# A change to a kernel

A Trainium2 kernel in raw Bass. Each change is traced through the code before it is run; then its result is given, and at the end why.

## The inputs

From the reference program:

~~~python
kernel_name = 'mk_prb_d1_jaxref_r8_c2dca7'
_drawn_inputs = setup_inputs
def setup_inputs(seed: int=0):
    np.random.seed(seed)
    _w = jnp.asarray
    def _L0_attn_setup():
        import math
        import jax, jax.numpy as jnp
        import numpy as np
        B, S, D, H = (1, 256, 256, 16)
        HD = D // H
        SCALE = HD ** (-0.5)
        EPS = 1e-05
        def _layernorm(y, w, b):
            mu = jnp.mean(y, -1, keepdims=True)
            var = jnp.mean((y - mu) ** 2, -1, keepdims=True)
            return (y - mu) * jax.lax.rsqrt(var + EPS) * w + b
        key = jax.random.key(seed)
        ks = jax.random.split(key, 8)
        std = D ** (-0.5)
        return {'x': jax.random.normal(ks[0], (B, S, D), jnp.float32), 'wq': jax.random.normal(ks[1], (D, D), jnp.float32) * std, 'wk': jax.random.normal(ks[2], (D, D), jnp.float32) * std, 'wv': jax.random.normal(ks[3], (D, D), jnp.float32) * std, 'wg': jax.random.normal(ks[4], (D, D), jnp.float32) * std, 'wo': jax.random.normal(ks[5], (D, D), jnp.float32) * std, 'ln_w': jnp.ones((D,), jnp.float32), 'ln_b': jnp.zeros((D,), jnp.float32)}
    _L0_attn_in = _L0_attn_setup()
    def _L0_ffn_setup():
        import jax, jax.numpy as jnp
        import numpy as np
        B, S, H = (1, 64, 256)
        I = 192
        E = 32
        K = 4
        SCALE = 1.8
        key = jax.random.key(seed)
        ks = jax.random.split(key, 9)
        init = lambda k, shape: jax.random.normal(k, shape, jnp.float32) * (1.0 / np.sqrt(shape[-1]))
        return {'x': jax.random.normal(ks[0], (B, S, H), jnp.float32), 'router_w': init(ks[1], (E, H)), 'router_b': jnp.zeros((E,), jnp.float32), 'gate_w': init(ks[2], (E, I, H)), 'up_w': init(ks[3], (E, I, H)), 'down_w': init(ks[4], (E, H, I)), 'shared_gate_w': init(ks[5], (I, H)), 'shared_up_w': init(ks[6], (I, H)), 'shared_down_w': init(ks[7], (H, I))}
    _L0_ffn_in = _L0_ffn_setup()
    _d = {'L0_attn_x': _L0_attn_in['x'], 'L0_attn_wq': _L0_attn_in['wq'], 'L0_attn_wk': _L0_attn_in['wk'], 'L0_attn_wv': _L0_attn_in['wv'], 'L0_attn_wg': _L0_attn_in['wg'], 'L0_attn_wo': _L0_attn_in['wo'], 'L0_attn_ln_w': _L0_attn_in['ln_w'], 'L0_attn_ln_b': _L0_attn_in['ln_b'], 'L0_ffn_router_w': _L0_ffn_in['router_w'], 'L0_ffn_router_b': _L0_ffn_in['router_b'], 'L0_ffn_gate_w': _L0_ffn_in['gate_w'], 'L0_ffn_up_w': _L0_ffn_in['up_w'], 'L0_ffn_down_w': _L0_ffn_in['down_w'], 'L0_ffn_shared_gate_w': _L0_ffn_in['shared_gate_w'], 'L0_ffn_shared_up_w': _L0_ffn_in['shared_up_w'], 'L0_ffn_shared_down_w': _L0_ffn_in['shared_down_w']}
    _x0 = _d['L0_attn_x']
    _d['L0_attn_x'] = jax.random.normal(jax.random.fold_in(jax.random.key(seed), 1), (2, 512, 256), dtype=_x0.dtype)
    del _x0
    return _d
def setup_inputs(seed=0):
    import zlib
    import numpy as np
    out = dict(_drawn_inputs(seed))
    spreads = {'L0_attn_ln_w': (1.0, 0.2), 'L0_attn_ln_b': (0.0, 0.1), 'L0_ffn_router_b': (0.0, 0.1)}
    factors = {}
    for name, (base, spread) in spreads.items():
        noise = np.random.default_rng([zlib.crc32(name.encode()), seed]).standard_normal(out[name].shape)
        drawn = base * np.exp(spread * noise) if base else spread * noise
        out[name] = jnp.asarray(drawn.astype(out[name].dtype))
    for name, factor in factors.items():
        out[name] = (out[name] * factor).astype(out[name].dtype)
    return out
~~~

## The kernel

This version passes the check below. Parts that the changes do not touch are left out, as marked.

~~~python
from contextlib import ExitStack
import numpy as np
import concourse.bass as bass
from concourse import mybir
F32 = mybir.dt.float32
BF16 = mybir.dt.bfloat16
U32 = mybir.dt.uint32
I32 = mybir.dt.int32
ALU = mybir.AluOpType
ACT = mybir.ActivationFunctionType
AX_X = mybir.AxisListType.X
P = 128
BATCH, SEQ, D = 2, 512, 256
TOK = BATCH * SEQ
NT = TOK // P
CPB = SEQ // P
KT = D // P
# ... lines 18 to 21 left out
E, TOPK, I = 32, 4, 192
I2 = I - P
RSCALE = 1.8
ROWS = TOK * TOPK
NA = NT * TOPK
# ... lines 27 to 38 left out
STATIC_O = 4
MAX_O = (TOPK * (TOK - P) // SUB) // SUBS
NB = E + MAX_O
O_BASE = (6, 9, 12, 14)
RING = 8
# ... lines 44 to 49 stand in the diff
CT = 32
C_ID = 0
C_BM = C_ID + P
C_QD = C_BM + P
C_KD = C_QD + KT * P
C_GC = C_KD + H
C_PM = C_GC + KT
# ... lines 57 to 63 stand in the diff
def head_of_slot(s):
    r, g, par = s // 4, s // 2 % 2, s % 2
    return HG * g + 2 * r + par
def constants():
    gammas = (1.0 - np.exp(np.linspace(np.log(1 / 32), np.log(1 / 64), H)).astype(np.float32)).astype(np.float64)
# ... lines 69 to 72 left out
    for g in range(KT):
        row_gamma = gammas[HG * g + i // HD]
        c[:, C_QD + g * P:C_QD + (g + 1) * P] = SCALE * row_gamma[:, None] ** (i[None, :] + 1)
        c[:, C_GC + g] = row_gamma ** P
    c[:, C_KD:C_KD + H] = gammas[None, :] ** (P - 1 - i[:, None])
    for par in range(2):
        c[:, C_PM + par] = i // HD % 2 == par
# ... lines 80 to 85 stand in the diff
    c[:, C_ED:C_ED + E] = E * P - P - P * e[None, :]
    dist = i[None, :] - i[:, None]
    decay = np.zeros((P, H, P))
    for s in range(H):
# ... lines 90 to 109 left out
SENT = [sum(k % YRING == w for k in range(len(SEQ_Y))) for w in range(YRING)]
X_ORDER = [b for b in SEQ_X if b[0] == "O" or b[1] % 2 == 0]
X_AT = {b: k for k, b in enumerate(X_ORDER)}
def build(nc, x, consts, decay, w_router, w_qkvg, w_out, lnwb, rbias, w_exp, w_ovf2, w_shared, xn_rows, xnt_rows, y_rows, out):
    with ExitStack() as ctx:
        def sb(name, shape, dt=F32):
            return ctx.enter_context(nc.sbuf_tensor(name, shape, dt))
        def sem(name):
            return ctx.enter_context(nc.semaphore(name))
# ... lines 119 to 124 left out
        def early(*shape, dt=F32):
            n = int(np.prod(shape)) * mybir.dt.size(dt) // 4
            ap = arena[:, used[0]:used[0] + n]
            used[0] += n
            assert used[0] <= arena.shape[1]
            if dt != F32:
                ap = ap.bitcast(dt)
            if len(shape) == 2:
                ap = ap.rearrange("p (a b) -> p a b", a=shape[0])
            return ap
# ... lines 135 to 137 left out
        cst = sb("cst", [P, C_END])
        rw = sb("rw", [P, NA])
        codes = sb("codes", [P, NB, 2], U32)
        eid_row = sb("eid_row", [1, P + 1], I32)
        xnT = early(KT, TOK)
        wqkvg = early(KT, 4 * D)
# ... lines 144 to 149 stand in the diff
        ex = early(NT, TOPK)
        exs = early(NT)
        chosen = early(NA, E, dt=BF16)
        mask = early(NT, E, dt=BF16)
        lt_bf = early(P, dt=BF16)
        iota_bf = early(P, dt=BF16)
# ... lines 156 to 164 left out
        slot_k = early(NA)
        slot_i = early(NA, dt=U32)
        blk_i = early(NA, dt=U32)
        pos_i = early(NA, dt=U32)
        blk_f = early(NA)
        pos_f = early(NA)
        inv = early(2 * NB)
        unused = early(NB)
        code_f = early(NB)
# ... lines 174 to 176 left out
        qk = early(2, 4 * P)
# ... lines 178 to 184 left out
        qeo = early(2, 2 * KT * P)
        qd = early(2, KT * P)
# ... lines 187 to 213 left out
        pos_hot = xg_mem[:, :].bitcast(BF16).rearrange("p (a b) -> p a b", a=NA)
        xb_mem = sb("xb_mem", [P, 5 * KT * P])
        xbT = xb_mem[:, 0:4 * KT * P].rearrange("p (a b) -> p a b", a=2)
        xbO = xb_mem[:, 4 * KT * P:5 * KT * P]
        y_mem = sb("y_mem", [P, YRING * D])
        ysb = y_mem[:, :].rearrange("p (a b) -> p a b", a=YRING)
# ... lines 220 to 225 stand in the diff
        hA = h_mem[:, 4 * P:8 * P].rearrange("p (a b) -> p a b", a=4)
        hC = h_mem[:, 8 * P:10 * P].rearrange("p (a b) -> p a b", a=2)
        silO = h_mem[:, 12 * P:12 * P + I]
        hO = h_mem[:, 12 * P + I:12 * P + 2 * I]
# ... lines 230 to 238 left out
        back = w_early[:, 0:NA * D].rearrange("p (t k d) -> p t k d", t=NT, k=TOPK)
        bank = [ctx.enter_context(nc.psum_tensor(f"bank{i}", [P, 512], F32)) for i in range(8)]
        ps_tr, ps_qk, ps_vg, ps_sg, ps_s0, ps_s1, ps_y, ps_po = bank
        ps_s = [ps_s0, ps_s1, ps_sg, ps_tr]
        ps_f = [ps_s0, ps_y, ps_po, ps_y]
        ps_xt, ps_gu, ps_dn, ps_og, ps_ot = [ps_qk, ps_vg], [ps_s0, ps_s1], [ps_sg, ps_tr], ps_y, ps_po
        ps_sa, ps_sc = ps_xt, ps_gu
        ident = cst[:, C_ID:C_ID + P]
        x_in = [sem(f"x_in{i}") for i in range(NT // 2)]
        c_in = sem("c_in")
        r_in = sem("r_in")
# ... lines 250 to 253 left out
        dve_step = sem("dve_step")
# ... lines 255 to 258 left out
        xnT_ps = sem("xnT_ps")
        xnT_sb = sem("xnT_sb")
        lg_ps = sem("lg_ps")
        lg_sb = sem("lg_sb")
# ... lines 263 to 268 stand in the diff
        ytok_sb = sem("ytok_sb")
        mo_sb = sem("mo_sb")
        nm_sb = sem("nm_sb")
        vg_ps = sem("vg_ps")
# ... lines 273 to 305 left out
        hot_sb = sem("hot_sb")
# ... lines 307 to 346 left out
        wtd_sb = sem("wtd_sb")
        tot_sb = [sem(f"tot_sb{i}") for i in range(NT)]
        block = ctx.enter_context(nc.Block())
        x_v = x.rearrange("b (t p) d -> p (b t) d", p=P)
# ... lines 351 to 356 stand in the diff
        def landed_with(p):
            return p // BATCH_IN * BATCH_IN + BATCH_IN - 1 if p < EARLY else p
        def later_rounds(eng, body):
            eng.wait_ge(eid_sb, 1)
# ... lines 361 to 369 left out
        def _(sp):
            def tokens_in(u):
                s = slice(2 * u, 2 * u + 2)
# ... lines 373 to 382 left out
            for half in range(2):
                s = slice(half * NT // 2, (half + 1) * NT // 2)
                sp.wait_ge(xn_done, (half + 1) * NT // 2)
                sp.dma_start(xn_rows.rearrange("(t p) d -> p t d", p=P)[:, s, :], xn[:, s, :]).then_inc(xn_out, 16)
            sp.wait_ge(xnT_sb, NT // 2)
            sp.dma_start(xnt_rows, xnT[:, :, :].rearrange("p g n -> p (g n)")).then_inc(xnt_out, 16)
# ... lines 389 to 426 left out
            for t in TOTAL_ORDER:
                sp.wait_ge(tot_sb[t], sum(n == t for pair in DVE_PARTS for n, _, _ in pair) + (t in POOL_TILES))
# ... lines 429 to 431 left out
        def _(act):
            act.dma_start(cst[:, :], consts).then_inc(c_in, 16)
            act.wait_ge(ones_sb, 1)
            nc.scalar.activation(zT[:, 0:1], ones_bf[:, 0:1], ACT.Silu)
            act.dma_start(wr[:, :, :], w_router).then_inc(r_in, 16)
            act.dma_start(rb[:, :], rbias.partition_broadcast(P)).then_inc(r_in, 16)
            def take_features(u):
                act.wait_ge(xnT_ps, u + 1)
                nc.scalar.copy(xnT[:, :, 2 * u * P:2 * (u + 1) * P],
# ... lines 441 to 447 stand in the diff
                if t >= 3:
                    act.wait_ge(z_sb, t - 2)
                nc.scalar.activation(gate[:, t % 3, :], ps_vg[:, D:2 * D], ACT.Silu).then_inc(vg_sb, 1)
            def take_transposed(t):
                act.wait_ge(trb_ps, t + 1)
                nc.scalar.copy(zT[:, :], ps_po[:, D:2 * D]).then_inc(trb_sb, 1)
            def take_outputs(t):
                act.wait_ge(y_ps, t + 1)
                nc.scalar.copy(yT[:, :], ps_y[:, 0:D]).then_inc(yt_sb, 1)
            def take_output_tokens(t):
                act.wait_ge(yt_ps, t + 1)
                nc.scalar.copy(ytok[:, t % 2, :], ps_y[:, D:2 * D]).then_inc(ytok_sb, 1)
            def normalise_output(t):
# ... lines 461 to 463 left out
                nc.scalar.activation(yn[:, t % 2, :], ytok[:, t % 2, :], ACT.Identity, scale=yrstd[:, t % 2:t % 2 + 1],
                                     bias=shift_y[:, t % 2:t % 2 + 1]).then_inc(yn_sb, 1)
            def take_pair_tokens(p):
                act.wait_ge(xt_ps, X_AT["P", 2 * p] + 1)
                need(act, gu_ps, 2 * (p - 1))
                nc.scalar.copy(xbT[:, p % 2, :], ps_xt[p % 2][:, :]).then_inc(xt_sb, 1)
            def take_overflow_tokens(j):
                act.wait_ge(xt_ps, X_AT["O", j] + 1)
                nc.scalar.copy(xbO, ps_ot[:, 0:KT * P]).then_inc(xt_sb, 1)
            def gate_unit(n):
                act.wait_ge(gu_ps, n + 1)
                gu, c = ps_gu[n % 2], slice(2 * P, 3 * P)
# ... lines 476 to 480 left out
            def take_overflow_hidden():
                return nc.scalar.copy(hTO, ps_ot[:, KT * P:2 * KT * P])
            def copy_weights(i, j):
                e = act.value_load(eid_row[0:1, bass.ds(i, 1)], min_val=0, max_val=E - 1)
                return nc.scalar.copy(o_mem[:, j * OW:j * OW + XW], w_mem[:, bass.ds(e * EW, XW)])
# ... lines 486 to 520 left out
                    act.wait_ge(og_ps, O_BASE.index(s - 1) + 1)
                    gate_overflow(osil_sb)
            take_features(0)
            take_queries_keys(0)
            take_values_gate(0)
# ... lines 526 to 531 stand in the diff
                    take_pair_tokens(0)
                if t == 0:
                    take_features(1)
# ... lines 535 to 549 stand in the diff
            for s in range(PAIRS + 1):
                expert_step(s)
                if s == 1:
                    take_transposed(NT - 1)
            def later(q):
                act.wait_ge(l_xt, q + 1)
                nc.scalar.copy(xbO, ps_ot[:, 0:KT * P]).then_inc(l_xb, 1)
# ... lines 557 to 570 left out
            for n in POOL_TILES:
                act.wait_ge(back_in[n], 16)
                for k in range(TOPK):
                    a = n * TOPK + k
                    nc.scalar.activation(back[:, n, k, :], back[:, n, k, :], ACT.Copy,
                                         scale=rw[:, a:a + 1]).then_inc(wtd_sb, 1)
        @block.gpsimd
        def _(pool):
            steps = [0]
            def step(ins):
# ... lines 581 to 595 stand in the diff
                step(nc.gpsimd.tensor_tensor(yrstd[:, s], yvar[:, :], minus_half[:, 0:1], ALU.pow))
                step(nc.gpsimd.tensor_scalar(ynewton[:, :], yrstd[:, s], yrstd[:, s], yhalf[:, :], ALU.mult, ALU.mult))
                step(nc.gpsimd.tensor_scalar(yrstd[:, s], ynewton[:, :], 1.5, yrstd[:, s], ALU.add, ALU.mult))
                nc.gpsimd.tensor_scalar(shift_y[:, s], yrstd[:, s], ymv[:, 0:1], -1.0, ALU.mult, ALU.mult
                                        ).then_inc(nm_sb, 1)
            def gate_output(t):
# ... lines 602 to 604 left out
                step(nc.gpsimd.tensor_tensor(z1[:, :], yn[:, t % 2, :], lnw[:, :], ALU.mult))
                step(nc.gpsimd.tensor_tensor(z1[:, :], z1[:, :], lnb[:, :], ALU.add))
                pool.wait_ge(vg_sb, 2 * (t + 1))
                nc.gpsimd.tensor_tensor(z[:, t % 2, :], z1[:, :], gate[:, t % 3, :], ALU.mult).then_inc(z_sb, 1)
# ... lines 609 to 629 left out
            def spread_values(t):
# ... lines 631 to 633 left out
                for par in range(2):
                    nc.gpsimd.tensor_copy(
                        vz[:, t % 2, :].rearrange("p (h c) -> p h c", c=2 * CT)[:, :, par * 3 * HD:par * 3 * HD + HD],
                        v[:, t % 2, :].rearrange("p (h d) -> p h d", d=2 * HD)[:, :, par * HD:(par + 1) * HD]
# ... lines 638 to 643 left out
            token_scale(0, slice(0, 2))
            nc.gpsimd.memset(ones_e[:, :], 1.0)
            step(nc.gpsimd.memset(vz[:, :, :], 0.0))
            token_scale(1, slice(2, NT))
# ... lines 648 to 658 stand in the diff
                    spread_values(t + 1)
                if t >= 1:
                    gate_output(t - 1)
                if t >= T_INVERT:
                    for k in range(3 * (t - T_INVERT), min(3 * (t - T_INVERT) + 3, RING)):
# ... lines 664 to 685 left out
            for i, n in enumerate(POOL_TILES):
                pool.wait_ge(sadd_sb, n + 1)
                for k in range(TOPK):
                    pool.wait_ge(wtd_sb, TOPK * i + k + 1)
                    ins = nc.gpsimd.tensor_tensor(x_sb[:, n, :], x_sb[:, n, :], back[:, n, k, :], ALU.add)
                    if k < TOPK - 1:
                        step(ins)
                    else:
                        ins.then_inc(tot_sb[n], 1)
        @block.vector
        def _(dve):
            steps = [0]
            def step(ins):
                steps[0] += 1
                ins.then_inc(dve_step, 1)
                dve.wait_ge(dve_step, steps[0])
            def refine(i, s):
                y, a, h = rstd[:, s], newton[:, s], half_v[:, s]
                dve.wait_ge(pow_sb, i + 1)
                step(nc.vector.tensor_tensor(a, y, y, ALU.mult))
                step(nc.vector.tensor_tensor(a, a, h, ALU.mult))
                step(nc.vector.scalar_tensor_tensor(y, a, 1.5, y, ALU.add, ALU.mult))
# ... lines 708 to 713 left out
            def normalise(t):
                nc.vector.tensor_scalar(xn[:, t, :], x_sb[:, t, :], mv[:, t, 0:1], rstd[:, t:t + 1],
                                        ALU.subtract, ALU.mult).then_inc(xn_done, 1)
            def scale_moments(s):
                nc.vector.tensor_scalar(var_eps[:, s], mv[:, s, 1], EPS, None, ALU.add)
                nc.vector.tensor_scalar(half_v[:, s], mv[:, s, 1], EPS, -0.5, ALU.add, ALU.mult).then_inc(mom_sb, 1)
# ... lines 720 to 723 left out
            scale_moments(slice(0, 2))
            refine(0, slice(0, 2))
# ... lines 726 to 731 left out
                last = aggregate(t)
            step(last)
            scale_moments(slice(2, NT))
            refine(1, slice(2, NT))
# ... lines 736 to 745 stand in the diff
                for t in range(NT):
                    last = nc.vector.max(top[:, t, :], logits[:, t, :])
                step(last)
                for t in range(NT):
                    last = nc.vector.max_index(topi[:, t, :], top[:, t, :], logits[:, t, :])
                step(last)
                nc.vector.tensor_tensor(ex[:, :, :], top[:, :, 0:TOPK], top[:, :, 0:1].broadcast_to([P, NT, TOPK]),
                                        ALU.subtract).then_inc(soft_in, 1)
                step(nc.vector.tensor_copy(topf[:, :, :], topi[:, :, 0:TOPK]))
                step(nc.vector.tensor_tensor(
                    chosen[:, :, :], cst[:, C_IO:C_IO + E].unsqueeze(1).broadcast_to([P, NA, E]),
                    topf[:, :, :].rearrange("p t k -> p (t k)").unsqueeze(2).broadcast_to([P, NA, E]), ALU.is_equal))
                by_k = chosen[:, :, :].rearrange("p (t k) e -> p t k e", k=TOPK)
                step(nc.vector.tensor_tensor(mask_half[:, :, :, :], by_k[:, :, 0:2], by_k[:, :, 2:4], ALU.add))
                nc.vector.tensor_tensor(mask[:, :, :], mask_half[:, :, 0], mask_half[:, :, 1], ALU.add).then_inc(mask_sb, 1)
            def weigh_choices():
# ... lines 762 to 764 left out
                nc.vector.scalar_tensor_tensor(rw[:, :].rearrange("p (t k) -> p t k", k=TOPK), ex[:, :, :], RSCALE,
                                               exs[:, :].unsqueeze(2).broadcast_to([P, NT, TOPK]), ALU.mult, ALU.mult)
            def take_ranks():
                dve.wait_ge(rank_ps, 1)
                r = ps_qk[:, D:2 * D].rearrange("p (t e) -> p t e", t=NT)
                nc.vector.tensor_tensor(ranks[:, :, :], r, cst[:, C_EB:C_EB + E].unsqueeze(1).broadcast_to([P, NT, E]),
                                        ALU.add)
                nc.vector.tensor_scalar(spill[:, :, :], r, float(P), None, ALU.is_ge)
                nc.vector.tensor_scalar(over_i[:, :], ps_qk[:, 0:E], float(P), float(SUB - 1 - P), ALU.max, ALU.add
                                        ).then_inc(rank_sb, 1)
            def rank_slots():
# ... lines 776 to 780 left out
                step(nc.vector.tensor_tensor_scan(ends[:, :], ones_e[:, :], nsub[:, :], 0.0, ALU.mult, ALU.add))
                step(nc.vector.tensor_tensor(base[:, :], ends[:, :], nsub[:, :], ALU.subtract))
                step(nc.vector.scalar_tensor_tensor(shift[:, :], base[:, :], float(SUB), cst[:, C_ED:C_ED + E],
                                                    ALU.mult, ALU.add))
                step(nc.vector.tensor_tensor(spill[:, :, :], spill[:, :, :],
                                             shift[:, :].unsqueeze(1).broadcast_to([P, NT, E]), ALU.mult))
                step(nc.vector.tensor_tensor(ranks[:, :, :], ranks[:, :, :], spill[:, :, :], ALU.add))
                step(nc.vector.tensor_tensor(
                    prod[:, :, :].rearrange("p (t k) e -> p t k e", k=TOPK),
                    chosen[:, :, :].rearrange("p (t k) e -> p t k e", k=TOPK),
                    ranks[:, :, :].unsqueeze(2).broadcast_to([P, NT, TOPK, E]), ALU.mult))
            def assign_slots():
                step(nc.vector.reduce_sum(slot_k[:, :], prod[:, :, :], AX_X))
                step(nc.vector.tensor_copy(slot_i[:, :], slot_k[:, :]))
                step(nc.vector.tensor_scalar(blk_i[:, :], slot_i[:, :], P.bit_length() - 1, None,
# ... lines 796 to 814 stand in the diff
            def make_codes():
                dve.wait_ge(inv_sb, 1)
                nc.vector.tensor_scalar(unused[:, :], inv[:, 0:NB], 0.0, cst[:, C_FILL:C_FILL + 1],
                                        ALU.is_equal, ALU.mult)
                step(nc.vector.tensor_scalar(code_f[:, :], inv[:, 0:NB], float(P), float(-P), ALU.mult, ALU.add))
                step(nc.vector.tensor_tensor(code_f[:, :], code_f[:, :], unused[:, :], ALU.add))
                step(nc.vector.tensor_tensor(codes[:, 0:NB, 1], code_f[:, :], inv[:, NB:2 * NB], ALU.add))
                nc.vector.tensor_scalar(codes[:, 0:NB, 0], codes[:, 0:NB, 1], TOK - 1, None,
                                        ALU.bitwise_and).then_inc(codes_in, 1)
                step(nc.vector.tensor_scalar(rounds_i[0:1, :], ends[0:1, E - 1:E], float(STATIC_O * SUBS - SUBS + 1),
                                             float(-(STATIC_O * SUBS - SUBS + 1)), ALU.max, ALU.add))
                nc.vector.tensor_scalar(eid_row[:, P:P + 1], rounds_i[0:1, :], SUBS.bit_length() - 1, None,
                                        ALU.logical_shift_right)
                step(nc.vector.tensor_scalar(le[:, :], ends[:, :], cst[:, C_PI:C_PI + 1], None, ALU.is_le))
                step(nc.vector.reduce_sum(eid[:, :], le[:, :], AX_X))
                nc.vector.tensor_scalar(eid[:, :], eid[:, :], float(E - 1), None, ALU.min).then_inc(eid_in, 1)
            def take_block_experts():
                dve.wait_ge(eid_ps, 1)
                nc.vector.tensor_copy(eid_row[:, 0:P], ps_qk[0:1, 0:P]).then_inc(eid_sb, 1)
            def decay_scores(t, r):
# ... lines 835 to 837 left out
                nc.vector.tensor_tensor(st[:, 4 * r * P:4 * (r + 1) * P], ps_s[r][:, :],
                                        dec[:, 4 * r * P:4 * (r + 1) * P], ALU.mult).then_inc(sc_sb, 1)
            def decay_keys(t):
                dve.wait_ge(kt_ps, states_before(t) + 1)
                nc.vector.tensor_tensor(ktok[:, :].rearrange("p (h d) -> p h d", h=H),
                                        ps_po[:, 0:D].rearrange("p (h d) -> p h d", h=H),
                                        cst[:, C_KD:C_KD + H].unsqueeze(2).broadcast_to([P, H, HD]),
                                        ALU.mult).then_inc(kt_sb, 1)
            def update_state(t):
                dve.wait_ge(pr_ps, states_before(t) + 1)
                first = t % CPB == 0
                to = state if first else pmask
                ins = nc.vector.tensor_tensor(to[:, :].rearrange("p (g n) -> p g n", g=KT),
                                              ps_po[:, 0:KT * P].rearrange("p (g n) -> p g n", g=KT),
                                              cst[:, C_BM:C_BM + P].unsqueeze(1).broadcast_to([P, KT, P]), ALU.mult)
                if first:
                    ins.then_inc(st_sb, 1)
                    return
                step(ins)
                for g in range(KT):
                    s = slice(g * P, (g + 1) * P)
                    last = nc.vector.scalar_tensor_tensor(state[:, s], state[:, s], cst[:, C_GC + g:C_GC + g + 1],
                                                          pmask[:, s], ALU.mult, ALU.add)
                last.then_inc(st_sb, 1)
            def add_residual(t):
                dve.wait_ge(o_ps, t + 1)
                nc.vector.tensor_tensor(x_sb[:, t, :], x_sb[:, t, :], ps_po[:, D:2 * D], ALU.add).then_inc(res_sb, 1)
            def output_moments(t):
# ... lines 866 to 868 left out
                nc.vector.tensor_scalar(yvar[:, :], ymv[:, 1:2], EPS, None, ALU.add)
                nc.vector.tensor_scalar(yhalf[:, :], ymv[:, 1:2], EPS, -0.5, ALU.add, ALU.mult).then_inc(mo_sb, 1)
            def multiply_unit(n):
                dve.wait_ge(sil_sb, 2 * (n + 1))
                gu, p, c = ps_gu[n % 2], n // 2, slice(2 * P, 3 * P)
                need(dve, dn_ps, 2 * (p - 1))
                nc.vector.tensor_tensor(hA[:, n % 4, :], silA[:, n % 2, :], gu[:, P:2 * P], ALU.mult).then_inc(h_sb, 1)
                half = slice(0, I2) if n % 2 == 0 else slice(I2, P)
                nc.vector.tensor_tensor(hC[half, p % 2, :], silC[0:I2, n % 2, :], gu[0:I2, c], ALU.mult).then_inc(h_sb, 1)
# ... lines 878 to 881 left out
            def multiply_overflow(signal):
                nc.vector.tensor_tensor(hO[:, 0:P], silO[:, 0:P], ps_og[:, P:2 * P], ALU.mult).then_inc(signal, 1)
                nc.vector.tensor_tensor(hO[:, P:I], silO[:, P:I], ps_og[:, 2 * P:2 * P + I2], ALU.mult).then_inc(signal, 1)
# ... lines 885 to 910 left out
            for t in range(NT):
                for r in range(HG // 2):
                    decay_scores(t, r)
                if t % CPB > 0:
                    update_state(t - 1)
                if t >= 1:
                    output_moments(t - 1)
                if t == T_RANK + 1:
# ... lines 919 to 927 stand in the diff
                if t >= 2:
                    add_residual(t - 2)
                if t == 0:
                    take_logits()
                if t % CPB < CPB - 1:
# ... lines 933 to 935 left out
                if t == T_RANK:
                    take_ranks()
                if t == T_RANK + 1:
                    weigh_choices()
                if t == T_INVERT:
                    take_inverse()
                    make_codes()
                if t == T_EXPERT:
# ... lines 944 to 965 left out
            def shared_hidden(i):
                dve.wait_ge(ssil_sb, 2 * (i + 1))
                need(dve, sdn_ps, 2 * (i - 1))
                nc.vector.tensor_tensor(hSA[:, i % 2, :], silSA, ps_sa[i % 2][:, 2 * P:4 * P], ALU.mult).then_inc(sh_sb, 1)
                for j in range(2):
                    half, c = slice(j * I2, (j + 1) * I2), slice(j * P, (j + 1) * P)
                    nc.vector.tensor_tensor(hSC[half, i % 2, :], silSC[0:I2, c], ps_sc[i % 2][0:I2, c], ALU.mult
                                            ).then_inc(sh_sb, 1)
            def add_shared(i):
                for j in range(2):
                    n = 2 * i + j
                    dve.wait_ge(sdn_ps, n + 1)
                    nc.vector.tensor_tensor(x_sb[:, n, :], x_sb[:, n, :], ps_dn[j][:, 0:D], ALU.add).then_inc(sadd_sb, 1)
# ... lines 979 to 982 left out
            for pair in DVE_PARTS:
# ... lines 984 to 986 left out
                for k in range(TOPK):
                    for n, lo, hi in pair:
# ... lines 989 to 993 left out
                        a = n * TOPK + k
                        ins = nc.vector.scalar_tensor_tensor(x_sb[:, n, lo:hi], back[:, n, k, lo:hi], rw[:, a:a + 1],
                                                             x_sb[:, n, lo:hi], ALU.mult, ALU.add)
                        if k < TOPK - 1:
                            steps[0] += 1
                            done[n, lo] = steps[0]
                            ins.then_inc(dve_step, 1)
                        else:
                            ins.then_inc(tot_sb[n], 1)
        @block.tensor
        def _(pe):
            def warm_up(n):
                for _ in range(n):
                    nc.tensor.matmul(ps_y[:, :], ones_bf[:, :], ones_bf[:, :].unsqueeze(1).broadcast_to([P, 4, P]),
# ... lines 1008 to 1010 left out
            pe.wait_ge(c_in, 16)
            def transpose_tokens(u):
                pe.wait_ge(xn_done, 2 * u + 2)
                if u == 3:
                    pe.wait_ge(xnT_sb, 2)
                for g in range(KT):
                    for j in range(2):
# ... lines 1018 to 1030 stand in the diff
                pe.wait_ge(mask_sb, 1)
                nc.tensor.matmul(ps_qk[:, D:2 * D], lt_bf[:, :], mask[:, :, :].rearrange("p t e -> p (t e)"),
                                 start=True, stop=False, skip_group_check=True)
                for t in range(NT - 1):
                    after = NT - 1 - t
                    nc.tensor.matmul(ps_qk[:, D + (t + 1) * E:2 * D].rearrange("p (t e) -> p t e", e=E), ones_bf[:, :],
                                     mask[:, t:t + 1, :].broadcast_to([P, after, E]),
                                     start=False, stop=True, skip_group_check=True)
                for t in range(NT):
                    last = nc.tensor.matmul(ps_qk[:, 0:E], ones_bf[:, :], mask[:, t, :],
                                            start=False, stop=(t == NT - 1), skip_group_check=True)
# ... lines 1042 to 1047 stand in the diff
                last.then_inc(inv_ps, 1)
            def tokens(g, t):
                return xnT[:, g, t * P:(t + 1) * P]
            def project_qk(t):
                if t >= 1:
                    pe.wait_ge(qk_sb, t)
                if t == T_RANK + 2:
                    pe.wait_ge(rank_sb, 1)
                if t == T_INVERT + 2:
                    pe.wait_ge(inv_sb, 1)
                for m in range(2 * KT):
                    for g in range(KT):
                        last = nc.tensor.matmul(ps_qk[:, m * P:(m + 1) * P], wqkvg[:, g, m * P:(m + 1) * P],
                                                tokens(g, t), start=(g == 0), stop=(g == KT - 1))
                last.then_inc(qk_ps, 1)
            def project_vg(t):
                if t >= 1:
                    pe.wait_ge(vg_sb, 2 * t)
                for g in range(KT):
                    last = nc.tensor.matmul(ps_vg[:, :], tokens(g, t), wqkvg[:, g, 2 * D:4 * D],
# ... lines 1068 to 1074 stand in the diff
                    for r in range(HG // 2):
                        rows = slice(CT * r, CT * (r + 1))
                        q = qeo[rows, t % 2, :].rearrange("p (a n) -> p a n", a=2)[:, :, g * P:(g + 1) * P]
                        last = nc.tensor.matmul(ps_s[r][:, 2 * g * P:2 * (g + 1) * P],
                                                qk[rows, t % 2, (KT + g) * P:(KT + g + 1) * P],
# ... lines 1080 to 1082 left out
            def transpose_keys(t):
# ... lines 1084 to 1088 left out
                for g in range(KT):
                    last = nc.tensor.transpose(ps_po[:, g * P:(g + 1) * P],
                                               qk[:, t % 2, (KT + g) * P:(KT + g + 1) * P], ident)
                last.then_inc(kt_ps, 1)
            def route(t):
                pe.wait_ge(qk_sb, t + 2)
                if t == T_RANK:
                    route_ranks()
                if t == T_INVERT:
                    route_inverse()
                if t == T_EXPERT:
                    pe.wait_ge(eid_in, 1)
                    nc.tensor.matmul(ps_qk[0:1, 0:P], eid[:, :], ident[:, :], start=True, stop=True).then_inc(eid_ps, 1)
            def chunk_products(t):
                pe.wait_ge(kt_sb, states_before(t) + 1)
                pe.wait_ge(vg_sb, 2 * (t + 1))
                for g in range(KT):
                    last = nc.tensor.matmul(ps_po[:, g * P:(g + 1) * P], ktok[:, g * P:(g + 1) * P],
                                            v[:, t % 2, g * P:(g + 1) * P], start=True, stop=True)
                last.then_inc(pr_ps, 1)
            def from_state(t):
                need(pe, ytok_sb, t)
# ... lines 1111 to 1116 stand in the diff
            def weigh_values(t):
                pe.wait_ge(sc_sb, 4 * t + 4)
                pe.wait_ge(vz_sb, 2 * (t + 1))
                for g in range(KT):
                    for par in range(2):
                        for r in range(HG // 2):
                            s = 4 * r + 2 * g + par
                            h = head_of_slot(s)
                            last = nc.tensor.matmul(ps_y[CT * r:CT * (r + 1), g * P:(g + 1) * P],
                                                    vz[:, t % 2, h * CT:(h + 1) * CT], st[:, s * P:(s + 1) * P],
                                                    start=(g == 0 and par == 0 and t % CPB == 0),
                                                    stop=(par == 1), skip_group_check=True)
                last.then_inc(y_ps, 1)
            def transpose_outputs(t):
                pe.wait_ge(yt_sb, t + 1)
                for g in range(KT):
                    last = nc.tensor.transpose(ps_y[:, D + g * P:D + (g + 1) * P], yT[:, g * P:(g + 1) * P], ident)
                last.then_inc(yt_ps, 1)
            def transpose_back(t):
# ... lines 1136 to 1138 left out
                for g in range(KT):
                    last = nc.tensor.transpose(ps_po[:, D + g * P:D + (g + 1) * P], z[:, t % 2, g * P:(g + 1) * P], ident)
                last.then_inc(trb_ps, 1)
            def project_out(t):
# ... lines 1143 to 1145 left out
                o = ps_po[:, D:2 * D]
# ... lines 1147 to 1149 left out
            def transpose_pair(p):
# ... lines 1151 to 1155 left out
                for j in range(2):
                    k = AT["P", 2 * p + j]
                    for g in range(KT):
                        last = nc.tensor.transpose(ps_xt[p % 2][:, (2 * g + j) * P:(2 * g + j + 1) * P],
                                                   xg[:, k % RING, g * P:(g + 1) * P], ident)
                last.then_inc(xt_ps, 1)
            def transpose_overflow(rows):
                for g in range(KT):
                    last = nc.tensor.transpose(ps_ot[:, g * P:(g + 1) * P], rows[:, g * P:(g + 1) * P], ident)
# ... lines 1165 to 1179 left out
            def down(p):
# ... lines 1181 to 1188 left out
                for j in range(2):
                    rows = slice(j * I2, (j + 1) * I2)
                    nc.tensor.matmul(ps_dn[j][:, 0:D], hC[rows, p % 2, :], w2[rows],
                                     start=False, stop=True).then_inc(dn_ps, 1)
            def overflow_gate_up():
                for g in range(KT):
                    for j in range(SUBS):
                        rows = slice(SUB * j, SUB * (j + 1))
                        o = j * OW + g * MB
                        last = nc.tensor.matmul(ps_og[rows, 0:MB], xbO[:, g * P + SUB * j:g * P + SUB * (j + 1)],
                                                o_mem[:, o:o + MB], start=(g == 0), stop=(g == KT - 1),
                                                skip_group_check=True)
                return last
            def transpose_overflow_hidden():
                for g, f in enumerate((0, I2)):
                    last = nc.tensor.transpose(ps_ot[:, (KT + g) * P:(KT + g + 1) * P], hO[:, f:f + P], ident)
                return last
            def overflow_down():
                for j in range(SUBS):
                    rows = slice(SUB * j, SUB * (j + 1))
                    nc.tensor.matmul(ps_og[rows, 0:D], hTO[:, SUB * j:SUB * (j + 1)],
                                     o_mem[:, j * OW + KT * MB:j * OW + XW], start=True, stop=False, skip_group_check=True)
                for j in range(SUBS):
                    rows = slice(SUB * j, SUB * (j + 1))
                    last = nc.tensor.matmul(ps_og[rows, 0:D], hTO[I2:P, P + SUB * j:P + SUB * (j + 1)],
                                            o_mem[I2:P, j * OW + XW:(j + 1) * OW], start=False, stop=True,
                                            skip_group_check=True)
# ... lines 1216 to 1266 left out
            pe.wait_ge(xnT_sb, 1)
# ... lines 1268 to 1272 left out
            for t in range(NT):
# ... lines 1274 to 1278 left out
                if t % CPB > 0:
# ... lines 1280 to 1284 left out
                if not more:
                    pe.wait_ge(eid_sb, 1)
                    transpose_pair(0)
                if t >= 2:
# ... lines 1289 to 1307 stand in the diff
            def later(q):
                pe.wait_ge(l_tok, 16 * (q + 1))
                transpose_overflow(ysb[:, 1, :]).then_inc(l_xt, 1)
                pe.wait_ge(l_xb, q + 1)
# ... lines 1312 to 1319 left out
            def shared_gate_up(i):
# ... lines 1321 to 1326 left out
                n = slice(i * 2 * P, (i + 1) * 2 * P)
# ... lines 1328 to 1333 left out
            def shared_down(i):
# ... lines 1335 to 1341 left out
                for j in range(2):
                    rows = slice(j * I2, (j + 1) * I2)
# ... lines 1344 to 1404 left out
~~~

## The check

Each version is built for the chip and then run in the instruction-level simulator with its race detector on. The run must end, and the outputs must be finite and agree with the reference within bounds. A version can fail by a data race, a semaphore race, a deadlock, NaN or inf, wrong values, a read of memory that it has not written, or a refusal by the build. The simulator fills memory that was never written with NaN and refuses most reads of bytes that still belong to an earlier tile. The race detector takes semaphore waits and drains, with what follows from them, as order. Queue order serves between TensorE's matmuls and transposes, except in the row-tile case below; on another engine it does not order a compute instruction's write after an earlier compute instruction's read, whatever the distance. It also counts as data races, when nothing orders them, two engines on one PSUM bank and 32-partition quadrant, reads included; two matmuls from different row tiles of one tiling mode into one bank and quadrant; and two Pool instructions in which different Q7 cores both read or both write the same 16 partitions, the cores being counted from each operand's start partition. A wait on an engine's compute instruction covers its earlier compute instructions. Most reads of SBUF or PSUM bytes last written under another tensor's name are refused, padding included.

## Change 1, to the kernel above

~~~diff
--- before.py
+++ after.py
@@ -44,6 +44,8 @@
 AHEAD = 4
 YRING = 4
 T_RANK, T_INVERT, T_EXPERT = 1, 5, 6
+HOT_STEPS = {(3, "y"): 8, (4, "tok"): 6, (4, "z"): 6, (4, "vg"): 6, (4, "y"): 6}
+HOT_PARTS = {(5, "tok"): 2, (5, "z"): 3, (5, "vg"): 3}
 DVE_PARTS, POOL_TILES = (((1, 0, D), (2, 0, D)), ((4, 0, D), (5, 0, D)), ((7, 0, D // 2), (7, D // 2, D))), (0, 3, 6)
 TOTAL_ORDER = (1, 2, 0, 4, 5, 3, 6, 7)
 WARM_UP = 20
@@ -57,7 +59,8 @@
 C_IO = C_PM + 2
 C_PI = C_IO + P
 C_FILL = C_PI + 1
-C_LT = C_FILL + 1
+C_TK = C_FILL + 1
+C_LT = C_TK + NA
 C_EB = C_LT + P
 C_ED = C_EB + E
 C_END = C_ED + E
@@ -80,6 +83,9 @@
     c[:, C_IO:C_IO + P] = i[None, :]
     c[:, C_PI] = i
     c[:, C_FILL] = ROWS + P + i
+    for t in range(NT):
+        for k in range(TOPK):
+            c[:, C_TK + t * TOPK + k] = 1 + k * NT + t
     c[:, C_LT:C_LT + P] = i[:, None] < i[None, :]
     e = np.arange(E)
     c[:, C_EB:C_EB + E] = P * e[None, :]
@@ -144,6 +150,7 @@
         wr = early(KT, E)
         rb = early(E)
         logits = early(NT, E)
+        lgT = early(2 * P)
         top = early(NT, 8)
         topi = early(NT, 8, dt=U32)
         topf = early(NT, TOPK)
@@ -220,6 +227,7 @@
         mask_half = y_mem[:, 0:NT * E].bitcast(BF16).rearrange("p (t k e) -> p t k e", t=NT, k=TOPK // 2)
         prod = y_mem[:, 0:NA * E].rearrange("p (a b) -> p a b", a=NA)
         h_mem = sb("h_mem", [P, 12 * P + 2 * I + 2 * P])
+        blk_hot = xb_mem[:, 0:NA * NB // 2].bitcast(BF16).rearrange("p (a b) -> p a b", a=NA)
         blk_code = h_mem[:, 0:NA * NB].bitcast(BF16).rearrange("p (a b) -> p a b", a=NA)
         silA = h_mem[:, 0:2 * P].rearrange("p (a b) -> p a b", a=2)
         silC = h_mem[:, 2 * P:4 * P].rearrange("p (a b) -> p a b", a=2)
@@ -263,6 +271,12 @@
         qk_ps = sem("qk_ps")
         qk_sb = sem("qk_sb")
         q_ready = sem("q_ready")
+        qd_ready = sem("qd_ready")
+        lgT_ps = sem("lgT_ps")
+        lgT_sb = sem("lgT_sb")
+        pos_sb = sem("pos_sb")
+        abs_sb = sem("abs_sb")
+        pos_hot_sb = sem("pos_hot_sb")
         vz_sb = sem("vz_sb")
         yt_sb = sem("yt_sb")
         yt_ps = sem("yt_ps")
@@ -351,6 +365,8 @@
         out_v = out.rearrange("b (t p) d -> p (b t) d", p=P)
         def states_before(t):
             return sum(1 for u in range(t) if u % CPB < CPB - 1)
+        def state_reads(t):
+            return sum(1 for u in range(t + 1) if u % CPB > 0)
         def need(eng, semaphore, value):
             if not isinstance(value, int) or value > 0:
                 eng.wait_ge(semaphore, value)
@@ -441,7 +457,30 @@
                                ps_f[u][:, :].rearrange("p (g n) -> p g n", g=KT)).then_inc(xnT_sb, 1)
             def take_queries_keys(t):
                 act.wait_ge(qk_ps, t + 1)
+                if t == 0:
+                    act.wait_ge(c_in, 16)
+                for par in range(2):
+                    nc.scalar.activation(qeo[:, t % 2, par * KT * P:(par + 1) * KT * P], ps_qk[:, 0:KT * P], ACT.Copy,
+                                         scale=cst[:, C_PM + par:C_PM + par + 1]).then_inc(q_ready, 1)
                 nc.scalar.copy(qk[:, t % 2, :], ps_qk[:, :]).then_inc(qk_sb, 1)
+            def take_logits_transposed():
+                act.wait_ge(lgT_ps, 1)
+                nc.scalar.copy(lgT[:, :], ps_po[:, 0:2 * P]).then_inc(lgT_sb, 1)
+            hot = [0, 0]
+            def hot_positions(t, place):
+                for _ in range(HOT_STEPS.get((t, place), 0)):
+                    a = hot[0]
+                    if a == 0:
+                        act.wait_ge(pos_sb, 1)
+                    nc.scalar.activation(pos_hot[:, a, :], iota_bf[:, :], ACT.Abs, scale=-1.0, bias=pos_f[:, a:a + 1]
+                                         ).then_inc(abs_sb, 1)
+                    hot[0] += 1
+                for _ in range(HOT_PARTS.get((t, place), 0)):
+                    s = slice(hot[1] * NA // 8, (hot[1] + 1) * NA // 8)
+                    act.wait_ge(abs_sb, NA)
+                    nc.scalar.activation(pos_hot[:, s, :], pos_hot[:, s, :], ACT.Relu, scale=-1.0, bias=1.0
+                                         ).then_inc(pos_hot_sb, 1)
+                    hot[1] += 1
             def take_values_gate(t):
                 act.wait_ge(vg_ps, t + 1)
                 nc.scalar.copy(v[:, t % 2, :], ps_vg[:, 0:D]).then_inc(vg_sb, 1)
@@ -526,6 +565,7 @@
             for t in range(NT):
                 if t >= 1:
                     take_output_tokens(t - 1)
+                hot_positions(t, "tok")
                 if t + 1 < NT:
                     take_queries_keys(t + 1)
                 else:
@@ -535,15 +575,19 @@
                     take_features(2)
                 if t >= 2:
                     take_transposed(t - 2)
+                hot_positions(t, "z")
                 if t + 1 < NT:
                     take_values_gate(t + 1)
                 else:
                     take_pair_tokens(1)
                 if t == 0:
                     take_features(3)
+                    take_logits_transposed()
                 if t >= 1:
                     normalise_output(t - 1)
+                hot_positions(t, "vg")
                 take_outputs(t)
+                hot_positions(t, "y")
                 if t == 0:
                     act.wait_ge(soft_in, 1)
                     nc.scalar.activation(ex[:, :, :], ex[:, :, :], ACT.Exp).then_inc(soft_ex, 1)
@@ -581,15 +625,10 @@
                 steps[0] += 1
                 ins.then_inc(pool_seq, 1)
                 pool.wait_ge(pool_seq, steps[0])
-            def mask_queries(t):
+            def decay_queries(t):
                 pool.wait_ge(qk_sb, t + 1)
-                if t == 0:
-                    pool.wait_ge(c_in, 16)
-                q = qk[:, t % 2, 0:KT * P]
-                for par in range(2):
-                    nc.gpsimd.tensor_scalar(qeo[:, t % 2, par * KT * P:(par + 1) * KT * P], q,
-                                            cst[:, C_PM + par:C_PM + par + 1], None, ALU.mult).then_inc(q_ready, 1)
-                nc.gpsimd.tensor_tensor(qd[:, t % 2, :], q, cst[:, C_QD:C_QD + KT * P], ALU.mult).then_inc(q_ready, 1)
+                nc.gpsimd.tensor_tensor(qd[:, t % 2, :], qk[:, t % 2, 0:KT * P], cst[:, C_QD:C_QD + KT * P], ALU.mult
+                                        ).then_inc(qd_ready, 1)
             def output_scale(t):
                 s = slice(t % 2, t % 2 + 1)
                 pool.wait_ge(mo_sb, t + 1)
@@ -648,11 +687,10 @@
             pool.wait_ge(c_in, 16)
             nc.gpsimd.tensor_copy(iota_bf[:, :], cst[:, C_IO:C_IO + P])
             nc.gpsimd.tensor_copy(lt_bf[:, :], cst[:, C_LT:C_LT + P]).then_inc(pool_cst, 1)
-            mask_queries(0)
             spread_values(0)
             for t in range(NT):
-                if t + 1 < NT:
-                    mask_queries(t + 1)
+                if (t + 1) % CPB > 0:
+                    decay_queries(t + 1)
                 if t >= 1:
                     output_scale(t - 1)
                 if t + 1 < NT:
@@ -736,10 +774,13 @@
             for t in range(2, NT):
                 normalise(t)
             def take_logits():
-                dve.wait_ge(lg_ps, NT)
+                dve.wait_ge(lg_ps, 1)
                 dve.wait_ge(r_in, 32)
-                ins = nc.vector.tensor_tensor(logits[:, :, :], ps_po[:, 0:NT * E].rearrange("p (t e) -> p t e", t=NT),
-                                              rb[:, :].unsqueeze(1).broadcast_to([P, NT, E]), ALU.add)
+                for h in range(2):
+                    ins = nc.vector.tensor_tensor(
+                        logits[:, :, :].rearrange("p (j h) e -> p j h e", h=2)[:, :, h],
+                        ps_po[:, (2 + h) * P:(3 + h) * P].rearrange("p (j e) -> p j e", e=E),
+                        rb[:, :].unsqueeze(1).broadcast_to([P, NT // 2, E]), ALU.add)
                 ins.then_inc(lg_sb, 1)
             def choose_experts():
                 dve.wait_ge(lg_sb, 1)
@@ -796,19 +837,16 @@
                                              ALU.logical_shift_right))
                 step(nc.vector.tensor_scalar(pos_i[:, :], slot_i[:, :], P - 1, None, ALU.bitwise_and))
                 nc.vector.tensor_copy(blk_f[:, :], blk_i[:, :])
-                step(nc.vector.tensor_copy(pos_f[:, :], pos_i[:, :]))
-            def one_hot_positions(part):
-                for a in range(part * NA // 2, (part + 1) * NA // 2):
-                    nc.vector.tensor_scalar(pos_hot[:, a, :], iota_bf[:, :], pos_f[:, a:a + 1], None, ALU.is_equal)
+                nc.vector.tensor_copy(pos_f[:, :], pos_i[:, :]).then_inc(pos_sb, 1)
+            def one_hot_blocks():
+                nc.vector.tensor_tensor(blk_hot[:, :, :], cst[:, C_IO:C_IO + NB].unsqueeze(1).broadcast_to([P, NA, NB]),
+                                        blk_f[:, :].unsqueeze(2).broadcast_to([P, NA, NB]), ALU.is_equal)
             def code_blocks():
-                for a in range(NA):
-                    code = float(1 + a % TOPK * NT + a // TOPK)
-                    last = nc.vector.tensor_scalar(blk_code[:, a, 0:NB], iota_bf[:, 0:NB], blk_f[:, a:a + 1], code,
-                                                   ALU.is_equal, ALU.mult)
-                step(last)
+                step(nc.vector.tensor_tensor(blk_code[:, :, 0:NB], blk_hot[:, :, :],
+                                             cst[:, C_TK:C_TK + NA].unsqueeze(2).broadcast_to([P, NA, NB]), ALU.mult))
             def code_rows():
-                nc.vector.tensor_scalar(blk_code[:, :, NB:2 * NB], blk_code[:, :, 0:NB], 0.0, cst[:, C_PI:C_PI + 1],
-                                        ALU.is_gt, ALU.mult).then_inc(hot_sb, 1)
+                nc.vector.tensor_scalar(blk_code[:, :, NB:2 * NB], blk_hot[:, :, :], cst[:, C_PI:C_PI + 1], None,
+                                        ALU.mult).then_inc(hot_sb, 1)
             def take_inverse():
                 dve.wait_ge(inv_ps, 1)
                 nc.vector.tensor_copy(inv[:, :], ps_qk[:, 0:2 * NB]).then_inc(inv_sb, 1)
@@ -919,9 +957,9 @@
                     rank_slots()
                 if t == T_RANK + 2:
                     assign_slots()
-                    one_hot_positions(0)
                 if t == T_RANK + 3:
-                    one_hot_positions(1)
+                    dve.wait_ge(pos_sb, 1)
+                    one_hot_blocks()
                     code_blocks()
                 if t == T_INVERT:
                     code_rows()
@@ -1018,13 +1056,19 @@
                         o = (2 * g + j) * P
                         last = nc.tensor.transpose(ps_f[u][:, o:o + P], xn[:, 2 * u + j, g * P:(g + 1) * P], ident)
                 last.then_inc(xnT_ps, 1)
-            def router_logits(t):
-                if t == 0:
-                    pe.wait_ge(r_in, 32)
-                    pe.wait_ge(xnT_sb, NT // 2)
+            def router_logits():
+                pe.wait_ge(r_in, 32)
+                pe.wait_ge(xnT_sb, NT // 2)
                 for g in range(KT):
-                    last = nc.tensor.matmul(ps_po[:, t * E:(t + 1) * E], xnT[:, g, t * P:(t + 1) * P], wr[:, g, :],
-                                            start=(g == 0), stop=(g == KT - 1))
+                    for j in range(NT // 2):
+                        last = nc.tensor.matmul(ps_po[E * j:E * (j + 1), 0:2 * P], wr[:, g, :],
+                                                xnT[:, g, 2 * j * P:2 * (j + 1) * P],
+                                                start=(g == 0), stop=(g == KT - 1), skip_group_check=True)
+                last.then_inc(lgT_ps, 1)
+            def transpose_logits():
+                pe.wait_ge(lgT_sb, 1)
+                for h in range(2):
+                    last = nc.tensor.transpose(ps_po[:, (2 + h) * P:(3 + h) * P], lgT[:, h * P:(h + 1) * P], ident)
                 last.then_inc(lg_ps, 1)
             def route_ranks():
                 pe.wait_ge(pool_cst, 1)
@@ -1042,6 +1086,7 @@
                 last.then_inc(rank_ps, 1)
             def route_inverse():
                 pe.wait_ge(hot_sb, 1)
+                pe.wait_ge(pos_hot_sb, 8)
                 for a in range(NA):
                     last = nc.tensor.matmul(ps_qk[:, 0:2 * NB], pos_hot[:, a, :], blk_code[:, a, :],
                                             start=(a == 0), stop=(a == NA - 1))
@@ -1068,7 +1113,8 @@
                                             start=(g == 0), stop=(g == KT - 1))
                 last.then_inc(vg_ps, 1)
             def scores(t):
-                pe.wait_ge(q_ready, 3 * (t + 1))
+                pe.wait_ge(q_ready, 2 * (t + 1))
+                pe.wait_ge(qk_sb, t + 1)
                 if t >= 1:
                     pe.wait_ge(sc_sb, 4 * t)
                 for g in range(KT):
@@ -1111,6 +1157,7 @@
                 if t % CPB == 0:
                     return
                 pe.wait_ge(st_sb, states_before(t))
+                pe.wait_ge(qd_ready, state_reads(t))
                 for g in range(KT):
                     nc.tensor.matmul(ps_y[:, g * P:(g + 1) * P], state[:, g * P:(g + 1) * P],
                                      qd[:, t % 2, g * P:(g + 1) * P], start=(g == 0), stop=False, skip_group_check=True)
@@ -1289,19 +1336,23 @@
                     transpose_back(t - 2)
                 if more:
                     project_vg(t + 1)
-                    route(t)
+                    if t in (T_RANK, T_EXPERT):
+                        route(t)
                 else:
                     transpose_pair(1)
                 if t == 0:
                     transpose_tokens(3)
-                    for n in range(NT):
-                        router_logits(n)
+                    router_logits()
                 if t >= 2:
                     project_out(t - 2)
                 from_state(t)
                 weigh_values(t)
+                if t == 0:
+                    transpose_logits()
                 if t % CPB < CPB - 1:
                     transpose_keys(t)
+                if t == T_INVERT:
+                    route(t)
             pe.wait_ge(vg_sb, 2 * NT)
             for s in range(PAIRS + 1):
                 expert_step(s)
~~~

### Trace

1. Hunks in order.
 - `HOT_STEPS`/`HOT_PARTS`: where ACT builds the 32 `pos_hot` rows.
 - `C_TK`: 32 new `cst` columns with codes `1 + k * NT + t`.
 - `lgT`: 256 fp32 columns of arena. `blk_hot`: bf16 view of `xb_mem`.
 - Semaphores `qd_ready`, `lgT_ps`, `lgT_sb`, `pos_sb`, `abs_sb`, `pos_hot_sb`; helper `state_reads`.
 - ACT: writes `qeo` from `ps_qk`, copies `lgT` from `ps_po`, runs the Abs and Relu passes, and places them in its loop.
 - Pool: `decay_queries` writes `qd` only, for tiles with t % 4 > 0.
 - DVE: `take_logits` in two halves; `pos_sb`; `one_hot_blocks`, `code_blocks` and `code_rows` rewritten; call sites.
 - PE: transposed router, `transpose_logits`, waits in `route_inverse`, `scores` and `from_state`; `route(5)` moved to the end of its trip.

2. Router. Output `ps_po[E*j:E*(j+1), 0:2P]`, j = 0..3, is [32, 256] from K = 128, so there are four column tiles and one row tile. `start=(g == 0)` clears one quadrant each. The bank held tokens of u = 2; `pe.wait_ge(xnT_sb, NT // 2)` covers that ACT copy. After transposition, half h has column 32j+e for token tile 2j+h, which is what `"p (j h) e -> p j h e"` selects. Values are right.

3. Does trip 0 deadlock? PE: `transpose_tokens(3)`, `router_logits`, `weigh_values(0)`, `transpose_logits`. ACT: `take_features(3)`, `take_logits_transposed`, `take_outputs(0)`. `lgT_sb` is raised before ACT waits on `y_ps`, so no cycle forms. DVE reads `ps_po` after `lg_ps` 1; whether `transpose_keys(0)` waits on `lg_sb` stands in left-out lines.

4. `qeo` on ACT. It writes slot t % 2 after `qk_ps` t+1. `project_qk(t)` follows `scores(t-2)` on PE, so the old reads are done. The masks in `cst` are covered by `act.wait_ge(c_in, 16)`. `q_ready` reaches 2(t+1), as `scores` asks: 2 at t = 0, 8 at t = 3, 16 at t = 7.

5. `qd`. Pool writes tiles 1, 2, 3, 5, 6, 7; `state_reads` gives 1, 2, 3, 3, 4, 5, 6 for t = 1..7, and `from_state` returns early at t = 0 and 4. Could ACT overwrite `qk` while Pool still reads it? `from_state(t)` waits for `qd_ready`, and `project_qk(t+2)` comes later on PE, so `qk_ps` carries the order to ACT. Tiles 0 and 4 have no Pool reader.

6. Removed Pool waits. At t = 3 Pool no longer waits for `qk_sb` 5 before `spread_values(4)`. Its own waits are left out. The values it copies come from ACT after `project_vg(4)`, which PE issues after `weigh_values(2)`, the last reader of that `vz` slot; a wait on those values would carry the order.

7. `pos_hot`. The counts are 8 + 6·4 = 32 Abs rows and 2 + 3 + 3 = 8 parts of 4 rows. |pos − iota| is an integer up to 127, exact in bf16, and Relu(1 − d) gives the one-hot. The first read of `pos_f` waits on `pos_sb`. `iota_bf` comes through Pool `pool_cst`, then PE `rank_ps`, then DVE. The in-place Relu reads what Abs wrote on the same engine, and `act.wait_ge(abs_sb, NA)` orders it. PE waits for `pos_hot_sb` 8, reached at ACT trip 5 before `take_outputs(5)`.

8. `route(5)` at the end of PE trip 5 waits for `qk_sb` 7 (ACT trip 5), `hot_sb` (DVE trip 5, `code_rows`) and `pos_hot_sb`. DVE reaches `take_inverse` after `decay_keys(5)`, whose `kt_ps` comes from `transpose_keys(5)`, issued before `route(5)`. `project_qk(7)` then waits for `inv_sb`. No cycle.

9. `blk_hot` on DVE at trip T_RANK + 3 = 4. The calls are `dve.wait_ge(pos_sb, 1)`, `one_hot_blocks()`, `code_blocks()`. The wait covers `blk_f`, written before `pos_f`. `one_hot_blocks` is one bare instruction: `nc.vector.tensor_tensor(blk_hot[:, :, :], ... ALU.is_equal)`, with neither `step` nor `then_inc`. The next DVE instruction is `step(nc.vector.tensor_tensor(blk_code[:, :, 0:NB], blk_hot[:, :, :], ...))`, reading all of `blk_hot`.

10. Is that read ordered after the write? `step` puts its wait after the wrapped instruction, so it orders `code_blocks` against what follows, not against what precedes. No semaphore wait or drain lies between the two. The Trainium skill's VectorE page says the pipeline flush between ops does not make a same-engine read-after-write safe, and that a tail read of the just-written tile came out stale. An intervening instruction would help there, but none stands here. Elsewhere the kernel wraps such producers, for instance `step(... code_f ...)` before `code_f` is read again. The pair is unordered on every run.

11. Remaining. `code_rows` reads `blk_hot` at trip 5 after the `step` of `code_blocks`, which covers both earlier writes. Its write half does not overlap the other. `take_pair_tokens(0)` reuses `xb_mem` only after `eid_sb`, downstream of `hot_sb`. `cst` grows 128 bytes; the arena size is left out.

12. Weighing: routing values, counts and cross-engine order hold in the printed lines. The certain fault is the unstepped write of `blk_hot` read by the next VectorE instruction at trip 4. The forecast is that the race detector reports a data race in SBUF there.

Verdict before the run: it fails with a data race (chance of passing: 6 in 100).

### Result

The version failed with a data race.

~~~text
RaceCondition: Single-core race (core 0)
READ(xb_mem) without proper synchronization with prior op WRITE(xb_mem) which is DVE instruction #126, but this READ is only synchronized with DVE instructions through #123.
Prior Instruction I-2131 : DVE TensorTensor wait:S[pos_sb]>=1 out=[dt.bfloat16@xb_mem_set:[[2560, 128], [1, 1920]]] in=[dt.float32@cst_set+532:[[886, 128], [0, 32], [1, 60]], dt.float32@w_mem_set+27304:[[41984, 128], [1, 32], [0, 60]]] op=AluOpType.is_equal 
Current Instruction I-2132 : DVE TensorTensor out=[dt.bfloat16@h_mem_set:[[4352, 128], [120, 32], [1, 60]]] in=[dt.bfloat16@xb_mem_set:[[2560, 128], [1, 1920]], dt.float32@cst_set+662:[[886, 128], [1, 32], [0, 60]]] op=AluOpType.mult  update:S[dve_step]++1
~~~

## Trying a fix

Steps 9 and 10 found it. `Prior Instruction I-2131`, DVE instruction #126, is the `is_equal` write of `blk_hot` in `xb_mem`. `I-2132` is the `mult` in `code_blocks`, synchronized only through #123. The write needs its own `step`; `code_rows` is already covered by that of `code_blocks`.

~~~diff
--- before.py
+++ after.py
@@ -840,6 +840,7 @@
                 nc.vector.tensor_copy(pos_f[:, :], pos_i[:, :]).then_inc(pos_sb, 1)
             def one_hot_blocks():
-                nc.vector.tensor_tensor(blk_hot[:, :, :], cst[:, C_IO:C_IO + NB].unsqueeze(1).broadcast_to([P, NA, NB]),
-                                        blk_f[:, :].unsqueeze(2).broadcast_to([P, NA, NB]), ALU.is_equal)
+                step(nc.vector.tensor_tensor(
+                    blk_hot[:, :, :], cst[:, C_IO:C_IO + NB].unsqueeze(1).broadcast_to([P, NA, NB]),
+                    blk_f[:, :].unsqueeze(2).broadcast_to([P, NA, NB]), ALU.is_equal))
             def code_blocks():
                 step(nc.vector.tensor_tensor(blk_code[:, :, 0:NB], blk_hot[:, :, :],
~~~

The wrapped write raises `dve_step`, and VectorE waits for that count before it issues the `mult` of `code_blocks`, so the whole of `blk_hot` is ordered. The counter rises by one for all later steps alike, and the wait depends only on an instruction already issued, so no deadlock arises. The remaining risk is a second fault hidden after trip 4, likely in the reuse of arena or `xg_mem` bytes in left-out lines. Chance of passing: 80 in 100.

The patched version passed the check.

The passing run confirms the cause and the forecast: no second fault followed, and the guess about reuse of arena or `xg_mem` bytes in left-out lines did not come true in the simulator. The patched version was not run on a chip. The patch cures the fault: the `mult` now waits for the completed write. The rest of the change stands.

## Why change 1 failed

The check orders a VectorE read after a VectorE write only by a semaphore wait or a drain, and the message demands that inside one engine. Before the change no such pair stood here: each `blk_code` row came from `iota_bf` and `blk_f` in one instruction with `ALU.is_equal, ALU.mult`, and `step(last)` covered them all before `code_rows` read them.

Whether a chip would be harmed is open. The Trainium skill's VectorE page measured stale reads between two consecutive VectorE ops without a semaphore on trn2, for a `[P,1]` statistic used as a scalar operand and for the tail of a tile just written. Here the `mult` reads `blk_hot` from its first element and comes to the tail last, which is neither measured case, and this exact pair was not run on a chip.

The trace in hindsight. The forecast before the first run was right, and steps 9 and 10 decided it: the bare write, then the rule that `step` puts its wait after the wrapped instruction.

Steps 3 and 6 rested on left-out lines: whether `transpose_keys(0)` waits on `lg_sb`, and what `spread_values` waits for. Steps 4 and 5 also rested on such lines: the calls of `scores` and `project_qk` in the TensorE loop are left out. Step 11 left the arena size open. The patched version passes with only `one_hot_blocks` altered, which settles these doubts for the simulator: no deadlock, no further race and no shortage of space.

To carry over. When a change puts a new intermediate buffer between VectorE instructions, check that a drain, or a wait, direct or through another engine, for the producer or for a later VectorE compute instruction, stands between the write and the first VectorE read of it; a `step` around the consumer orders only later instructions.
